# A change to a kernel

A Trainium2 kernel in raw Bass. Each change is traced through the code before it is run; then its result is given, and at the end why.

## The inputs

From the reference program:

~~~python
kernel_name = 'mk_adaln_attn_ffn_d1_seqx_r4_7770c5'
~~~

The reference program's inputs, by name, type and shape:

~~~text
x: float32 [2, 1024, 256]
fside_Bx2_0: float32 [2, 2]
condB_angle: float32 [2]
condB_zX: float32 [2]
condB_zY: float32 [2]
condB_zR: float32 [2]
L0_attn_WQ: float32 [256, 256]
L0_attn_bQ: float32 [256]
L0_attn_WK: float32 [256, 256]
L0_attn_bK: float32 [256]
L0_attn_WV: float32 [256, 256]
L0_attn_bV: float32 [256]
L0_attn_WO: float32 [16, 256]
L0_attn_bO: float32 [256]
L0_ffn_W_router: float32 [256, 8]
L0_ffn_b_router: float32 [8]
L0_ffn_W1: float32 [8, 256, 1024]
L0_ffn_b1: float32 [8, 1024]
L0_ffn_W2: float32 [8, 1024, 256]
L0_ffn_b2: float32 [8, 256]
~~~

## The kernel

This version passes the check below. Parts that the changes do not touch are left out, as marked.

~~~python
from contextlib import ExitStack
import concourse.bass as bass
import numpy as np
from concourse import mybir
ALU = mybir.AluOpType
ACT = mybir.ActivationFunctionType
AX_X = mybir.AxisListType.X
F32 = mybir.dt.float32
BF16 = mybir.dt.bfloat16
I32 = mybir.dt.int32
P = 128
NB, S, D = 2, 1024, 256
H, DH = 16, 16
E, FF = 8, 1024
SB = S // P
NBLK = NB * SB
DC = D // P
# ... lines 18 to 28 left out
PADW = 400
# ... lines 30 to 32 left out
KX = (D - 1) / S
KY = (S - 1) / D
SLOT_TILES = 2 * NB * S // P + E - 1
REGION = NB * S
HG = 4
NG = H // HG
# ... lines 39 to 47 stand in the diff
PART_SLOTS = 4
PROJ_BATCH = QK_CHUNKS + SB // 2
PROJECTION_WORDS = NB * S // P * H * (DH + 1) + 2 * 512 + PART_SLOTS * 3 * 256
ARENA = 37632
NEG = -1.0e30
CONST_PARTS = [("sheared", JB), ("row", SB), ("identity", P), ("mask_qk", P), ("mask_kq", P), ("before", P),
               ("lap_mid", P), ("lap_first", P), ("lap_last", P), ("lap_prev", P), ("lap_next", P),
               ("experts", E), ("tiles", SLOT_TILES), ("column", D), ("ones", P)]
CONST_AT, CONST_W = {}, 0
# ... lines 57 to 59 left out
def constants():
# ... lines 61 to 63 left out
    first, last = second.copy(), second.copy()
    first[1, 0] = 2
# ... lines 66 to 68 left out
    part = {
# ... lines 70 to 82 left out
class Steps:
    def __init__(self, eng, sem, base=0, hold=None):
        self.eng, self.sem, self.base, self.n = eng, sem, base, 0
        self.hold = hold or eng.wait_ge
    def mark(self, ins):
        ins.then_inc(self.sem, 1)
        self.n += 1
    def wait(self):
        self.hold(self.sem, self.base + self.n)
    def do(self, ins):
        self.mark(ins)
        self.wait()
def build(nc, x, shift, angle, zx, zy, zr, wq, bq, wk, bk, wv, bv, wo, bo, wr, br, w1, b1, w2, b2, consts, out):
    ctx = ExitStack()
    with ctx:
        def sb(name, shape, dt=F32):
            return ctx.enter_context(nc.sbuf_tensor(name, shape, dt))
        def sem(name):
            return ctx.enter_context(nc.semaphore(name))
        def dram(name, shape, dt=F32):
            return nc.dram_tensor(name, shape, dt, kind="Internal").ap()
# ... lines 104 to 113 left out
        def const(name):
            at, width = CONST_AT[name]
            return cst[:, at:at + width]
        ident = const("identity")
# ... lines 118 to 134 left out
        x1 = sb("x1", [P, NBLK, D])
# ... lines 136 to 139 left out
        ident_b = sb("ident_b", [P, P], BF16)
        mask_qk = sb("mask_qk", [P, P], BF16)
        mask_kq = sb("mask_kq", [P, P], BF16)
# ... lines 143 to 163 left out
        arena = sb("arena", [P, ARENA])
        def region(first=0):
            at = [first]
            def tile(shape, dt=F32):
                n = int(np.prod(shape))
                words = n if dt != BF16 else (n + 1) // 2
                flat = arena[:, at[0]:at[0] + words]
                at[0] += words
                assert at[0] <= ARENA, at[0]
                if dt != F32:
                    flat = flat.bitcast(dt)
                names = [f"a{i}" for i in range(len(shape))]
                if len(shape) == 1:
                    return flat
                return flat.rearrange(f"p ({' '.join(names)}) -> p {' '.join(names)}",
                                      **{n_: k for n_, k in zip(names, shape)})
            return tile
# ... lines 181 to 194 left out
        tile = region(ARENA - PROJECTION_WORDS)
        v_all = tile([NB, SB, H, DH + 1])
        resid = [tile([512]) for u in range(2)]
# ... lines 198 to 214 stand in the diff
        w1_all = tile([E, DC, FF])
        x_tile = tile([D])
        x_t = tile([DC, P])
# ... lines 218 to 225 left out
        psum = ctx.enter_context(nc.psum_tensor("psum", [P, 8, 512], F32))
        banks = [psum[:, i] for i in range(8)]
# ... lines 228 to 258 left out
        stack_in = sem("stack_in")
        v_ready = sem("v_ready")
        v_group_ready = sem("v_group_ready")
        scored = sem("scored")
        exp_done = sem("exp_done")
        pv_done = sem("pv_done")
        max_scored = sem("max_scored")
        max_read = sem("max_read")
        max_steps = sem("max_steps")
        neg_ready = sem("neg_ready")
        neg_parted = sem("neg_parted")
        neg_in = sem("neg_in")
        o_read = sem("o_read")
        z_turned = sem("z_turned")
        o_normed = sem("o_normed")
        x1_ready = sem("x1_ready")
        norm_steps = sem("norm_steps")
# ... lines 276 to 305 left out
        def warp_stages(eng):
# ... lines 307 to 315 left out
            with eng.Fori(0, SB // 4) as it:
                for i in range(2):
                    n = JB + 1 + i
                    yield "strip", 1, it * 2 + (i + 1), it * 2 + n, n % 2, it + n // 2
                    yield "taps", 0, it * 2 + i
            yield "project", 0
            with eng.Fori(SB // 2, SB) as it:
                yield "taps", 1, it
                yield "maxima", 0, it - SB // 2
# ... lines 325 to 382 stand in the diff
                for j in range(QK_CHUNKS):
                    kind, c, half = j // (2 * DC), j // 2 % DC, j % 2
                    sp.wait_ge(parts_ready, b * QK_CHUNKS + j + 1)
                    u = j % PART_SLOTS
                    sp.dma_start(qk_parts[kind, :, b * D + c * P:b * D + (c + 1) * P, half * 512:(half + 1) * 512]
# ... lines 388 to 390 left out
            def load_stack(n, g):
                if not isinstance(n, int) or n:
                    sp.wait_ge(stack_in, n * STACK_IN)
                for i, pair in enumerate(PRODUCTS):
                    for kind in range(2):
                        sp.dma_start(
                            stacks[i * DH:(i + 1) * DH, bass.ds(g, 1), kind].squeeze(1),
                            qk_parts[kind, pair[kind], bass.ds(n * (HG * DH), HG * DH)]
                            .rearrange("(h d) s -> d h s", h=HG)).then_inc(stack_in, 16)
# ... lines 400 to 403 left out
            for b in range(NB):
                sp.dma_start(padded_v[b, PAD_Y:PAD_Y + S, PAD_X:PAD_X + D], x[b]).then_inc(padded_done, 16)
# ... lines 406 to 417 left out
            for stage, b, *at in warp_stages(sp):
                if stage == "strip":
                    q, n, u, turn = at
# ... lines 421 to 439 left out
            def clear_pairs(part):
                rows = E * REGION // NG
# ... lines 442 to 444 left out
            def load_w1(e):
                sp.dma_start(w1_all[:, bass.ds(e, 1)].squeeze(1),
                             w1[bass.ds(e, 1)].squeeze(0).rearrange("(c p) f -> p c f", p=P)).then_inc(experts_in, 16)
            def load_w2(e):
                sp.dma_start(w2_all[:, e], w2[e].rearrange("(c p) d -> p c d", p=P)).then_inc(experts_in, 16)
# ... lines 450 to 474 stand in the diff
            for e in range(E - 4):
                load_w2(e)
            sp.wait_ge(slots_ready, NB)
# ... lines 478 to 480 left out
            def load_tile(t):
                sp.wait_ge(x_turned, t + 1)
                row = sp.value_load(tile_row[0:1, bass.ds(t, 1)], min_val=0, max_val=E * REGION - P)
                sp.dma_start(x_tile, pairs_x[bass.ds(row, P), :]).then_inc(x_in, 16)
            def load_home(t):
# ... lines 486 to 488 left out
                sp.dma_start(home_col[:], pair_home[bass.ds(row, P), :]).then_inc(home_in, 16)
# ... lines 490 to 512 left out
        def pool_hold(semaphore, value):
            nc.gpsimd.wait_ge(semaphore, value)
            nc.gpsimd.sem_inc(pool_held, 1)
# ... lines 516 to 567 left out
        def _(pool):
# ... lines 569 to 572 left out
            for stage, b, *at in warp_stages(pool):
                if stage == "strip":
                    q, n, u, turn = at
# ... lines 576 to 581 left out
                elif stage == "taps":
                    pair, = at
# ... lines 584 to 607 left out
                    with pool.If(beyond > 0):
                        for u in range(2):
                            steep_block(pool, b, pair * 2 + u, u, it)
            pool.wait_ge(xwT_done, NBLK + 2)
            g_ = nc.gpsimd
            g_.memset(v_group, 0.0).then_inc(v_cleared, 1)
            pool.wait_ge(v_cleared, 2)
            g_.memset(stacks[KROWS:KROWS + 3, :, 1], 1.0).then_inc(v_cleared, 1)
# ... lines 616 to 625 stand in the diff
                    for k in range(2):
                        g_.indirect_dma_start(pairs_x, bass.IndirectOffsetOnAxis(ap=x_index[:, k, i:i + 1], axis=0),
                                              du[:, i], None).then_inc(scattered, 16)
                for i in range(b * SB, (b + 1) * SB):
                    for k in range(2):
                        g_.indirect_dma_start(pair_home, bass.IndirectOffsetOnAxis(ap=x_index[:, k, i:i + 1], axis=0),
# ... lines 632 to 636 left out
            pool.wait_ge(pairs_cleared, 16 * (NG + 1))
# ... lines 638 to 645 left out
        def _(act):
# ... lines 647 to 657 left out
            act.dma_start(wo_rows[0:DH], wo).then_inc(weights_in, 16)
            act.dma_start(wo_rows[DH:DH + 1], bo.unsqueeze(0)).then_inc(weights_in, 16)
            act.dma_start(x1[:].rearrange("p (b i) d -> p b i d", b=NB),
                          x.rearrange("b (i p) d -> p b i d", p=P)).then_inc(weights_in, 16)
            for stage, b, *at in warp_stages(act):
                if stage == "strip":
                    q, n, u, turn = at
                    act.wait_ge(strip_stored[u], turn * 48 + 48)
                    for g in range(3):
                        k, half = g // 2, g % 2
# ... lines 668 to 672 left out
                elif stage == "taps":
                    pair, = at
                    steps = Steps(act, act_hats, pair * 4)
                    for u in range(2):
                        blk = pair * 2 + u
                        act.wait_ge(taps_landed[u], pair * 160 + 160)
# ... lines 679 to 688 left out
                        for ax in range(2):
                            h = hats[u][:, ax]
                            ins = nc.scalar.activation(h[:, 1], h[:, 3], ACT.Relu, bias=const("ones")[:, 0:1],
                                                       scale=-1.0)
                        ins.then_inc(hats_ready, 1)
                    for u in range(2):
                        blk = pair * 2 + u
                        act.wait_ge(warp_turned, blk + 1)
                        nc.scalar.activation(xwT[:, :, bass.ds(blk * P, P)],
                                             banks[6 + u][:, 0:D].rearrange("p (c q) -> p c q", c=DC),
                                             ACT.Copy).then_inc(xwT_done, 1)
                elif stage == "project":
                    act.wait_ge(weights_in, 16 * N_WEIGHTS)
                    for j in range(QK_CHUNKS):
                        kind, c, n = j // (2 * DC), j // 2 % DC, b * QK_CHUNKS + j
                        act.wait_ge(projected, b * PROJ_BATCH + j + 1)
                        if n >= PART_SLOTS:
# ... lines 706 to 741 stand in the diff
            def hidden(t):
                act.wait_ge(h_turned, t + 1)
                e = act.value_load(tile_expert[0:1, bass.ds(t, 1)], min_val=0, max_val=E - 1)
                for f in range(FC):
                    ins = nc.scalar.activation(hidden_t[:, f], banks[3 + f // 4][:, (f % 4) * P:(f % 4 + 1) * P],
# ... lines 747 to 752 left out
        def _(pe):
            pe.wait_ge(consts_in, 48)
            t_ = nc.tensor
            def chunk(bank, g, h, r):
                qb, kc, keys = chunk_of(r)
                head = bass.ds(h, 1)
                diagonal = qb // 4 == kc
                ins = t_.matmul(bank[:, 0:keys],
                                stacks[0:KROWS, bass.ds(g, 1), 0, head, qb * P:(qb + 1) * P].squeeze(1).squeeze(1),
                                stacks[0:KROWS, bass.ds(g, 1), 1, head, kc * 512:kc * 512 + keys].squeeze(1).squeeze(1),
                                start=True, stop=not diagonal)
                if diagonal:
                    at_ = qb * P - kc * 512
                    ins = t_.matmul(bank[:, at_:at_ + P], ident_b[:], mask_qk[:], start=False, stop=True)
                return ins
            def project_qk(bank, b, j):
                kind, c, half = j // (2 * DC), j // 2 % DC, j % 2
# ... lines 770 to 781 left out
            for stage, b, *at in warp_stages(pe):
                if stage == "strip":
                    q, n, u, turn = at
                    pe.wait_ge(band_landed[u], turn * 16 + 16)
                    for g in range(6):
                        k, half = g // 2, g % 2
# ... lines 788 to 792 left out
                        for r in range(4):
                            at_ = (4 * half + r) * PADW + x0
# ... lines 795 to 805 left out
                elif stage == "maxima":
                    h, = at
                    pe.wait_ge(stack_in, STACK_IN)
                    pe.wait_ge(masks_set, 3)
                    for r in range(CHUNKS // HG):
                        pe.wait_ge(max_read, h * (CHUNKS // HG) + (2 if r < 6 else r - 3))
                        chunk(banks[r % 6], 0, h, r).then_inc(max_scored, 1)
                elif stage == "project":
# ... lines 814 to 817 left out
                    if b:
                        pe.wait_ge(max_read, CHUNKS + 2)
                    for j in range(QK_CHUNKS):
                        project_qk(banks[j], b, j).then_inc(projected, 1)
                    for j in range(SB // 2):
                        pe.wait_ge(proj_read, b * QK_CHUNKS + j + 1)
                        project_v(banks[j], b, j).then_inc(projected, 1)
                    pe.wait_ge(proj_read, (b + 1) * QK_CHUNKS)
# ... lines 826 to 855 stand in the diff
                                        start=True, stop=True)
                elif what == "lap":
                    if last:
                        read("attend", min(i + 1, SB // 2 - 1))
# ... lines 860 to 869 left out
                elif what == "turn_du":
                    read("lap", i)
                    for m in range(2 * DC):
                        r, c = m // DC, m % DC
                        rows = du[:, b * SB + 2 * i + r]
# ... lines 875 to 881 left out
                elif what == "rank":
                    pe.wait_ge(chosen_ready, b + 1)
                    own = chosen[:, b * SB * E:(b + 1) * SB * E]
                    t_.matmul(bank[:, 0:SB * E], const("before"), own, start=True, stop=True)
                    ins = t_.matmul(bank[:, SB * E:2 * SB * E], const("ones"), own, start=True, stop=True)
# ... lines 887 to 943 stand in the diff
                    ins = t_.transpose(banks[2][:, c * P:(c + 1) * P], x_tile[:, c * P:(c + 1) * P], ident)
                ins.then_inc(x_turned, 1)
# ... lines 946 to 981 left out
            last = SLOT_TILES - 1
# ... lines 983 to 987 left out
        def _(dve):
# ... lines 989 to 1066 left out
            def rows_of(b):
# ... lines 1068 to 1101 left out
                dve.sem_inc(index_ready, 1)
# ... lines 1103 to 1117 left out
            dve.sem_inc(strips_turned, 12)
            dve.sem_inc(index_ready, 1)
            dve.sem_inc(strip_act, 3)
            dve.sem_inc(strip_dve, 3)
# ... lines 1122 to 1135 stand in the diff
            def what_it_leaves(b, j):
                kind, c, n = j // (2 * DC), j // 2 % DC, b * QK_CHUNKS + j
                dve.wait_ge(first_parts, n + 1)
# ... lines 1139 to 1150 left out
            def largest(bank, h, r):
                qb, kc, keys = chunk_of(r)
                return v.reduce_max(max_parts[:, kc, bass.ds(h * SB + qb, 1)], bank[:, 0:keys], AX_X)
            steps.do(v.memset(max_parts, -3.0e38))
            for stage, b, *at in warp_stages(dve):
                if stage == "strip":
                    q, n, u, turn = at
                    dve.wait_ge(strip_stored[u], turn * 48 + 48)
                    for g in range(3, 6):
                        k, half = g // 2, g % 2
                        w = XBLOCKS[k][1]
                        dve.wait_ge(strips_turned, n * 6 + g + 13)
                        v.tensor_copy(strip[u][0:w, k, 4 * half:4 * half + 4],
                                      banks[g][0:w, :].rearrange("p (r q) -> p r q", r=4)).then_inc(strip_dve, 1)
# ... lines 1165 to 1175 left out
                elif stage == "taps":
                    pair, = at
                    st = Steps(dve, warp_dve, pair * 10)
# ... lines 1179 to 1190 left out
                elif stage == "maxima":
                    h, = at
                    for r in range(CHUNKS // HG):
                        dve.wait_ge(max_scored, h * (CHUNKS // HG) + r + 1)
                        largest(banks[r % 6], h, r).then_inc(max_read, 1)
                elif stage == "project":
# ... lines 1197 to 1216 left out
                    dve.sem_inc(v_ready, 1)
            dve.wait_ge(xwT_done, NBLK + 2)
            steps.do(v.memset(z, 0.0))
            dve.wait_ge(max_read, CHUNKS + 2)
            lg, hot_1, hot_2, cand, both, pos = (rt[:, i] for i in range(6))
# ... lines 1222 to 1240 stand in the diff
                    v.tensor_copy(nr, bank[0:HG * SB, 0:P]).then_inc(max_read, 1)
                    dve.wait_ge(max_read, use + 3)
                    if not isinstance(n, int) or n:
                        dve.wait_ge(neg_in, n * 48)
                    st.do(v.tensor_copy(parts_[:, 0], nr))
                    st.do(v.tensor_tensor(nr, nr, parts_[:, 0], ALU.subtract))
# ... lines 1247 to 1272 stand in the diff
                        dve.sem_inc(x1_ready, SB)
                elif what == "lap":
                    rows = du[:, b * SB + 2 * i:b * SB + 2 * i + 2]
                    v.scalar_tensor_tensor(out=rows, in0=bank.rearrange("p (i d) -> p i d", i=2),
                                           scalar=z_cols[:, 1, b:b + 1], in1=rows, op0=ALU.mult,
                                           op1=ALU.add).then_inc(max_read, 1)
                elif what == "turn_du":
                    v.tensor_copy(du_t[i % 2].rearrange("p r c q -> p (r c q)"), bank).then_inc(max_read, 1)
                elif what == "logits":
                    v.tensor_tensor(lg[:, b * SB + 2 * i:b * SB + 2 * i + 2],
                                    bank[:, 0:2 * E].rearrange("p (i e) -> p i e", e=E),
                                    br_row[:].unsqueeze(1).broadcast_to([P, 2, E]), ALU.add).then_inc(max_read, 1)
                    if i == SB // 2 - 1:
                        dve.wait_ge(max_read, use + 3)
                        choose(b)
                elif what == "rank":
                    place(b, bank)
                    dve.sem_inc(max_read, 1)
                    dve.sem_inc(slots_ready, 1)
                elif what == "turn_b1":
                    v.tensor_copy(b1_cols.rearrange("p e f -> p (e f)"), bank[:, 0:E * FC]).then_inc(max_read, 1)
# ... lines 1294 to 1302 left out
            def choose(b):
# ... lines 1304 to 1319 left out
                dve.sem_inc(chosen_ready, 1)
            def place(b, bank):
# ... lines 1322 to 1324 left out
                before, cand_, idx_ = cand[:, own], cand[:, own], route[:, 6, own]
# ... lines 1326 to 1329 left out
                steps.do(v.tensor_tensor(pos[:, own], rank, before, ALU.add))
                stt(both[:, own], const("experts").unsqueeze(1).broadcast_to([P, SB, E]), float(REGION), pos[:, own],
                    ALU.mult, ALU.add)
                for k, hot in enumerate((hot_1, hot_2)):
                    tt(cand_, hot[:, own], both[:, own], ALU.mult)
# ... lines 1335 to 1349 stand in the diff
            ts(ex[:, 0], ex[:, 0], float(P - 1), ALU.add, 1.0 / P, ALU.mult)
            floor(ex[:, 1], ex[:, 0], ex_i[:], ex[:, 2])
            steps.do(v.tensor_copy(ex[:, 3], ex[:, 1]))
            for e in range(1, E):
                tt(ex[:, 3, e:e + 1], ex[:, 3, e - 1:e], ex[:, 3, e:e + 1], ALU.add)
            dve.wait_ge(pairs_cleared, 16 * (NG + 1))
# ... lines 1356 to 1367 left out
            dve.sem_inc(tiles_ready, 1)
# ... lines 1369 to 1373 left out
            def x_out(t):
                dve.wait_ge(x_turned, t + 2)
                v.tensor_copy(x_t, banks[2][:, 0:D].rearrange("p (c q) -> p c q", c=DC)).then_inc(x_t_ready, 1)
            def h_out(t):
                dve.wait_ge(h_made, t + 1)
                v.tensor_copy(h_tile.rearrange("p (a q) -> p a q", a=2), psum[:, 0:2]).then_inc(h_ready, 1)
# ... lines 1380 to 1408 left out
def kernel(**inputs):
# ... lines 1410 to 1413 left out
    for name in _INS:
        a = np.ascontiguousarray(inputs[name])
        arrays[name] = a
        args.append(nc.dram_tensor(name, a.shape, mybir.dt.from_np(a.dtype), kind="ExternalInput").ap())
    arrays["constants"] = constants()
    args.append(nc.dram_tensor("constants", arrays["constants"].shape, F32, kind="ExternalInput").ap())
    args.append(nc.dram_tensor("result", (NB, S, D), F32, kind="ExternalOutput").ap())
# ... lines 1421 to 1423 left out
~~~

## The check

Each version is built for the chip and then run in the instruction-level simulator with its race detector on. The run must end, and the outputs must be finite and agree with the reference within bounds. A version can fail by a data race, a semaphore race, a deadlock, NaN or inf, wrong values, a read of memory that it has not written, or a refusal by the build. The simulator fills memory that was never written with NaN and refuses most reads of bytes that still belong to an earlier tile. The race detector takes semaphore waits and drains, with what follows from them, as order. Queue order serves between TensorE's matmuls and transposes, except in the row-tile case below; on another engine it does not order a compute instruction's write after an earlier compute instruction's read, whatever the distance. It also counts as data races, when nothing orders them, two engines on one PSUM bank and 32-partition quadrant, reads included; two matmuls from different row tiles of one tiling mode into one bank and quadrant; and two Pool instructions in which different Q7 cores both read or both write the same 16 partitions, the cores being counted from each operand's start partition. A wait on an engine's compute instruction covers its earlier compute instructions. Most reads of SBUF or PSUM bytes last written under another tensor's name are refused, padding included.

## Change 1, to the kernel above

~~~diff
--- before.py
+++ after.py
@@ -39,9 +39,18 @@
 PRODUCTS = [(0, 0), (0, 1), (0, 2), (1, 0), (1, 1), (2, 0)]
 KROWS = DH * len(PRODUCTS)
 CHUNKS = HG * 12
-KEY_BLOCKS = [0, 4, 5, 6, 7, 1, 2, 3]
-CHUNKS_BEFORE = ([2] * 8 + [2, 2, 2, 1] * SB)[:26] + [0] * (SB * HG - 26)
-TURN_UNIT = 26
+STEPS = [(1, 0), (1, 7), (1, 1), (1, 6), (1, 2), (1, 5), (1, 3), (1, 4), (0, 0), (0, 3), (0, 1), (0, 2)]
+NS = len(STEPS)
+LATE_AT = 27648
+HALF_ENDS = {7: 1, 11: 0}
+SCORE_BANKS = 3
+OUT_BANK = 3
+SIDE_BANK = 4
+EARLY_PAIRS = {8: [(0, 7), (1, 7)], 9: [(0, 0), (1, 0)], 10: [(0, 1), (1, 1)], 11: [(0, 5), (1, 5)]}
+LATE_PAIRS = {0: [(0, 4), (1, 4)], 1: [(0, 2), (1, 2)], 2: [(0, 6), (1, 6)], 3: [(0, 9), (1, 9)],
+              4: [(0, 8), (1, 8)], 5: [(0, 3), (1, 3)], 6: [(0, 10), (1, 10)], 7: [(0, 11), (1, 11)]}
+LAST_PAIR = (1, 11)
+TURN_STEP = 8
 STACK_IN = 16 * 2 * len(PRODUCTS)
 N_WEIGHTS = 3 + 2 + 1 + 2 + 1 + 6
 QK_CHUNKS = 2 * DC * S // 512
@@ -198,17 +207,17 @@
         parts = [tile([3, 512], BF16) for u in range(PART_SLOTS)]
         tile = region()
         stacks = tile([NG, 2, HG, S], BF16)
-        probs = [[tile([S]) for h in range(HG)] for u in range(2)]
-        v_group = tile([SB, HG, 32])
+        probs = [[tile([512]) for h in range(HG)] for u in range(2)]
+        v_group = tile([2, SB, HG, 32])
         neg_max = tile([HG * SB])
         neg_rows = tile([P])
         neg_parts = tile([3, P], BF16)
-        o_group = tile([S])
+        o_group = tile([2, 512])
         normed = tile([4 * HG, DH + 1])
         inverse = tile([4 * HG])
         head_sum = tile([4, DH + 1])
         z = tile([NB, SB, DH + 1])
-        z_t = tile([S])
+        z_t = region(LATE_AT)([S])
         max_parts = region(ARENA - PROJECTION_WORDS - 2 * HG * SB)([2, HG * SB])
         du_t = [z_t[:, u * 512:(u + 1) * 512].rearrange("p (r c q) -> p r c q", r=2, c=DC) for u in range(2)]
         tile = region()
@@ -325,58 +334,58 @@
             yield "project", 1
         ROUTE_PLAN = [("lap", 0), ("lap", 1), ("lap", 2), ("lap", 3), ("turn_du", 0), ("turn_du", 1), ("logits", 0),
                       ("turn_du", 2), ("logits", 1), ("turn_du", 3), ("logits", 2), ("logits", 3), ("rank", 0)]
-        def side_plan(last, chunks, project):
-            plan = [[] for _ in range(SB * HG)]
-            i = 0
-            for unit in range(SB * HG):
-                for _ in range(CHUNKS_BEFORE[unit] if chunks else 0):
-                    plan[unit].append(("chunk", i))
-                    i += 1
-            if last:
-                plan[2 * HG - 1] += [("sum", 0), ("sum", 1)]
-            if project:
-                plan[3 * HG - 1] += [("turn_z", 0), ("turn_z", 1)]
-                plan[4 * HG - 1] += [("attend", k) for k in range(4)]
-            if chunks:
-                plan[TURN_UNIT] += [("turn_max", 0)]
+        def attention_plan():
+            plan = [[[] for _ in STEPS] for _ in range(2 * NG)]
+            for n in range(2 * NG):
+                at = plan[n]
+                for s in range(NS):
+                    if n == 0 and s in LATE_PAIRS:
+                        early = [pair for t in sorted(EARLY_PAIRS) for pair in EARLY_PAIRS[t]]
+                        at[s] += [("pair", early[s], 1)] + [("pair", p, 1) for p in LATE_PAIRS[s]]
+                    elif n + 1 < 2 * NG and s in LATE_PAIRS:
+                        at[s] += [("pair", p, n + 1) for p in LATE_PAIRS[s]]
+                    elif n + 2 < 2 * NG and s in EARLY_PAIRS:
+                        at[s] += [("pair", p, n + 2) for p in EARLY_PAIRS[s]]
+                if n + 1 < 2 * NG:
+                    at[TURN_STEP].append(("turn_max", 0, n + 1))
+                at[10].insert(0, ("sum", 1, n))
+                if n:
+                    at[2].insert(0, ("sum", 0, n - 1))
+                if n == NG:
+                    for i, s in ((0, 3), (1, 4)):
+                        at[s].append(("turn_z", i, 0))
+                    for i, s in ((0, 5), (1, 6), (2, 7), (3, 8)):
+                        at[s].append(("attend", i, 0))
+                if n == 2 * NG - 1:
+                    for (what, i), s in zip(ROUTE_PLAN, (1, 2, 3, 4, 5, 6, 6, 7, 7, 8, 8, 9, 11)):
+                        at[s].append((what, i, 0))
             return plan
-        def uses_of(plan):
-            return sum(map(len, plan))
+        ATTENTION = attention_plan()
+        FIRST_USE = CHUNKS + 1
+        LAST_USES = FIRST_USE + sum(len(uses) for at in ATTENTION for uses in at)
+        LAST_PLAN = ([("sum", 0, 2 * NG - 1), ("turn_z", 0, 1), ("turn_z", 1, 1)] + [("attend", k, 1) for k in range(4)]
+                     + [("turn_b1", 0, 1)] + [(what, i, 1) for what, i in ROUTE_PLAN])
+        LAST_RING = [4, 6, 5, 7, 0, 1, 2, 3]
+        USE_OF = {}
+        for n_, at_ in enumerate(ATTENTION):
+            for uses_ in at_:
+                for what_ in uses_:
+                    USE_OF[what_] = FIRST_USE + len(USE_OF)
+        for what_ in LAST_PLAN:
+            USE_OF[what_] = FIRST_USE + len(USE_OF)
+        assert USE_OF["sum", 0, 2 * NG - 1] == LAST_USES
+        USE_OF["turn_max", 0, 0] = CHUNKS
+        def side_banks(use):
+            if use >= LAST_USES:
+                return LAST_RING[(use - LAST_USES) % len(LAST_RING)]
+            return SIDE_BANK + 2 * (use % 2)
+        def uses_read_before(use):
+            if use >= LAST_USES:
+                return LAST_USES + max(use - LAST_USES - len(LAST_RING) + 1, 0)
+            return use - 1
         def chunk_of(r):
             qb, kc = (r, 0) if r < 4 else (4 + (r - 4) // 2, (r - 4) % 2)
             return qb, kc, min((qb + 1) * P - kc * 512, 512)
-        PLAN = side_plan(True, True, False)
-        FIRST_PLAN = side_plan(False, True, False)
-        NEXT_PLAN = side_plan(True, True, True)
-        END_PLAN = side_plan(True, False, False)
-        for step, use in enumerate(ROUTE_PLAN):
-            END_PLAN[min(9 + step, SB * HG - 1) if step < len(ROUTE_PLAN) - 1 else SB * HG - 1].append(use)
-        def attention_groups(eng):
-            m = CHUNKS + 1
-            yield 0, 0, 1, m, FIRST_PLAN, True
-            m += uses_of(FIRST_PLAN)
-            with eng.Fori(1, NG - 1) as g:
-                yield g, g, g + 1, (g - 1) * uses_of(PLAN) + m, PLAN, False
-            m += uses_of(PLAN) * (NG - 2)
-            yield NG - 1, NG - 1, 0, m, PLAN, False
-            m += uses_of(PLAN)
-            yield NG, 0, 1, m, NEXT_PLAN, False
-            m += uses_of(NEXT_PLAN)
-            with eng.Fori(1, NG - 1) as g:
-                yield g + NG, g, g + 1, (g - 1) * uses_of(PLAN) + m, PLAN, False
-            m += uses_of(PLAN) * (NG - 2)
-            yield 2 * NG - 1, NG - 1, None, m, END_PLAN, False
-        LAST_PLAN = ([("sum", 0), ("sum", 1), ("turn_z", 0), ("turn_z", 1)] + [("attend", k) for k in range(4)]
-                     + [("turn_b1", 0)] + ROUTE_PLAN)
-        LAST_BANKS = 8
-        def side_bank(last, use):
-            return (banks[(6 + use) % LAST_BANKS], LAST_BANKS) if last else (banks[6 + use % 2], 2)
-        def uses_until(plan, what):
-            return [use for unit in plan for use in unit].index(what) + 1
-        def z_batch(n):
-            return 0 if isinstance(n, int) and n <= NG or not isinstance(n, int) and n.max_val <= NG else 1
-        LAST_USES = (CHUNKS + 1 + uses_of(FIRST_PLAN) + uses_of(PLAN) * 2 * (NG - 2) + uses_of(PLAN)
-                     + uses_of(NEXT_PLAN) + uses_of(END_PLAN))
         @block.sync
         def _(sp):
             def store_parts(b):
@@ -450,25 +459,25 @@
             sp.wait_ge(homes_set, 1)
             sp.dma_start(pair_home.rearrange("(q p) one -> q (p one)", p=P), no_home).then_inc(pairs_cleared, 16)
             store_neg(0, 0)
-            with sp.Fori(0, NG - 1) as g:
+            for g in range(NG - 1):
                 store_neg(g + 1, g + 1)
-                sp.wait_ge(pv_done, (g + 1) * SB + 2)
+                sp.wait_ge(pv_done, (g + 1) * NS)
                 load_stack(g + NG, g)
                 clear_pairs(g)
             store_neg(NG, 0)
-            sp.wait_ge(pv_done, NG * SB + 2)
+            sp.wait_ge(pv_done, NG * NS)
             load_stack(2 * NG - 1, NG - 1)
             clear_pairs(NG - 1)
             load_w2(E - 1)
-            with sp.Fori(1, NG) as g:
+            for g in range(1, NG):
                 store_neg(g + NG, g)
-                sp.wait_ge(pv_done, (g + NG) * SB + 2)
+                sp.wait_ge(pv_done, (g + NG) * NS)
                 for i in range(2):
                     load_w1(g * 2 - 2 + i)
             sp.wait_ge(v_group_ready, 2 * NG)
             for e in (E - 3, E - 2):
                 load_w2(e)
-            sp.wait_ge(pv_done, 2 * NG * SB + 2)
+            sp.wait_ge(pv_done, 2 * NG * NS)
             for e in (E - 2, E - 1):
                 load_w1(e)
             sp.wait_ge(x1_ready, NBLK)
@@ -616,10 +625,12 @@
             pool.wait_ge(v_cleared, 3)
             def groups_of_v(b):
                 pool.wait_ge(v_ready, b + 1)
-                with pool.Fori(0, NG) as g:
-                    pool_hold(pv_done, (g + b * NG) * SB + 2)
-                    g_.tensor_copy(v_group[:, :, :, 0:DH + 1],
-                                   v_all[:, b, :, bass.ds(g * HG, HG)]).then_inc(v_group_ready, 1)
+                for g in range(NG):
+                    n = b * NG + g
+                    if n >= 2:
+                        pool.wait_ge(pv_done, (n - 1) * NS)
+                    g_.tensor_copy(v_group[:, n % 2, :, :, 0:DH + 1],
+                                   v_all[:, b, :, g * HG:(g + 1) * HG]).then_inc(v_group_ready, 1)
             def scatter(b):
                 pool.wait_ge(slots_ready, b + 1)
                 for i in range(b * SB, (b + 1) * SB):
@@ -706,36 +717,39 @@
                             act.wait_ge(parts_stored[j % PART_SLOTS], 16 * (n // PART_SLOTS))
                         nc.scalar.activation(parts[j % PART_SLOTS][:, 0], banks[j], ACT.Identity,
                                              bias=bqk[:, kind, c:c + 1]).then_inc(first_parts, 1)
-            def exponentials(n, j):
-                kt = KEY_BLOCKS[j]
-                act.wait_ge(pv_done, n * SB + (j + 1))
-                for h in range(HG):
-                    act.wait_ge(scored, n * (SB * HG) + (j * HG + h + 1))
-                    slot = (j * HG + h) % 2
-                    nc.scalar.activation(
-                        probs[j % 2][h][:, kt * P:S],
-                        psum[:, 2 * slot:2 * slot + 2].rearrange("p a q -> p (a q)")[:, kt * P:S],
-                        ACT.Exp, scale=DH ** -0.5).then_inc(exp_done, 1)
-            def copy_output(n):
-                act.wait_ge(pv_done, n * SB + (SB + 2))
-                act.wait_ge(o_normed, n + 1)
-                nc.scalar.activation(o_group.rearrange("p (a q) -> p a q", a=2), psum[:, 4:6],
-                                     ACT.Copy).then_inc(o_read, 1)
+            def exponential(n, s, h):
+                half, kt = STEPS[s]
+                at = n * NS + s
+                turn = at * HG + h
+                q0 = max(kt * P - half * 512, 0)
+                if at >= 2:
+                    act.wait_ge(pv_done, at - 1)
+                act.wait_ge(scored, turn + 1)
+                nc.scalar.activation(probs[at % 2][h][:, q0:512], banks[turn % SCORE_BANKS][:, q0:512],
+                                     ACT.Exp, scale=DH ** -0.5).then_inc(exp_done, 1)
+            def copy_output(n, half):
+                drain = 2 * n + 1 - half
+                act.wait_ge(pv_done, n * NS + (NS if half == 0 else 8))
+                if drain >= 2:
+                    act.wait_ge(o_normed, drain - 1)
+                nc.scalar.activation(o_group[:, half], banks[OUT_BANK], ACT.Copy).then_inc(o_read, 1)
             def scale(b):
                 act.wait_ge(x1_ready, SB * (b + 1))
                 nc.scalar.activation(du[:, b * SB:(b + 1) * SB].rearrange("p i d -> p (i d)"),
                                      x1[:, b * SB:(b + 1) * SB].rearrange("p i d -> p (i d)"), ACT.Identity,
                                      bias=z_cols[:, 4, b:b + 1], scale=z_cols[:, 3, b:b + 1]).then_inc(scaled, 1)
             act.wait_ge(z_ready, 2)
-            for n, _, _, _, plan, first in attention_groups(act):
-                if plan is END_PLAN:
+            for n in range(2 * NG):
+                if n == 2 * NG - 1:
                     scale(0)
-                exponentials(n, 0)
-                if not first:
-                    copy_output(n - 1)
-                for j in range(1, SB):
-                    exponentials(n, j)
-            copy_output(2 * NG - 1)
+                for s in range(NS):
+                    for h in range(HG):
+                        exponential(n, s, h)
+                        if h == 2 and s == 8:
+                            copy_output(n, 1)
+                        if h == 2 and s == 0 and n:
+                            copy_output(n - 1, 0)
+            copy_output(2 * NG - 1, 0)
             scale(1)
             act.wait_ge(gap_ready, 1)
             nc.scalar.activation(route[:, 1], route[:, 0], ACT.Exp).then_inc(gap_exp, 1)
@@ -826,30 +840,31 @@
                     pe.wait_ge(v_ready, b + 1)
             pe.wait_ge(masks_set, 3)
             pe.wait_ge(xwT_done, NBLK + 2)
-            def side(n, g, first_use, use, what, i):
-                last = isinstance(n, int) and n == 2 * NG
-                b = 1 if last else 0
-                plan = [LAST_PLAN] if last else END_PLAN
-                bank, again = side_bank(last, use)
-                pe.wait_ge(max_read, first_use + max(use - again + 1, 0) + 2)
+            def side(what, i, m):
+                use = USE_OF[what, i, m]
+                last = use >= LAST_USES
+                b = m
+                bank = banks[side_banks(use)]
+                pe.wait_ge(max_read, uses_read_before(use) + 2)
                 def read(what_, i_):
-                    pe.wait_ge(max_read, first_use + uses_until(plan, (what_, i_)) + 2)
-                if what == "chunk":
-                    ins = chunk(bank, g, i // (CHUNKS // HG), i % (CHUNKS // HG))
+                    pe.wait_ge(max_read, USE_OF[what_, i_, b] + 1 + 2)
+                if what == "pair":
+                    pair, r = i
+                    for k in range(2):
+                        ins = chunk(banks[side_banks(use) + k], m % NG, 2 * pair + k, r)
                 elif what == "turn_max":
-                    pe.wait_ge(neg_ready, n + 1)
+                    pe.wait_ge(neg_ready, m + 1)
                     ins = t_.transpose(bank[0:HG * SB, 0:P], neg_max, ident)
                 elif what == "sum":
-                    pe.wait_ge(o_read, n + 1)
+                    pe.wait_ge(o_read, 2 * m + 1 - i + 1)
                     for k in range(4):
-                        at_ = (4 * i + k) * P
-                        ins = t_.transpose(bank[:, k * P:(k + 1) * P], o_group[:, at_:at_ + P], ident)
+                        ins = t_.transpose(bank[:, k * P:(k + 1) * P], o_group[:, i, k * P:(k + 1) * P], ident)
                 elif what == "turn_z":
-                    pe.wait_ge(o_normed, n + 1)
+                    pe.wait_ge(o_normed, 2 * NG * (b + 1))
                     for k in range(4):
-                        ins = t_.transpose(bank[0:DH + 1, k * P:(k + 1) * P], z[:, z_batch(n), 4 * i + k], ident)
+                        ins = t_.transpose(bank[0:DH + 1, k * P:(k + 1) * P], z[:, b, 4 * i + k], ident)
                 elif what == "attend":
-                    pe.wait_ge(z_turned, z_batch(n) + 1)
+                    pe.wait_ge(z_turned, b + 1)
                     for k in range(2):
                         at_ = (2 * i + k) * P
                         ins = t_.matmul(bank[:, k * D:(k + 1) * D], z_t[0:DH + 1, at_:at_ + P], wo_rows[:],
@@ -887,57 +902,61 @@
                 elif what == "turn_b1":
                     ins = t_.transpose(bank[:, 0:E * FC], b1_rows[:], const("identity")[0:E * FC, 0:E * FC])
                 ins.then_inc(max_scored, 1)
-            def weighted(n, j, half):
-                kt = KEY_BLOCKS[j]
-                if half:
-                    pe.wait_ge(exp_done, n * (SB * HG) + (HG * (j + 1) + 2))
-                    if j == 0:
-                        pe.wait_ge(o_read, n + 1)
-                        pe.wait_ge(v_group_ready, n + 1)
+            def weighted(n, s):
+                half, kt = STEPS[s]
+                at = n * NS + s
+                q0 = max(kt * P - half * 512, 0)
+                first, last = kt == 0, s in HALF_ENDS
+                pe.wait_ge(exp_done, (at + 1) * HG)
+                if first:
+                    pe.wait_ge(v_group_ready, n + 1)
+                    if 2 * n + 1 - half:
+                        pe.wait_ge(o_read, 2 * n + 1 - half)
+                for h in range(HG):
+                    ins = t_.matmul(banks[OUT_BANK][32 * h:32 * h + 32, q0:512], v_group[:, n % 2, kt, h],
+                                    probs[at % 2][h][:, q0:512], start=first, stop=last)
+                ins.then_inc(pv_done, 1)
+            def score(n, s, h):
+                half, kt = STEPS[s]
+                g = n % NG
+                turn = (n * NS + s) * HG + h
+                if turn >= SCORE_BANKS:
+                    pe.wait_ge(exp_done, turn - SCORE_BANKS + 1)
                 q0 = max(kt * P, half * 512)
-                for h in range(HG):
-                    ins = t_.matmul(banks[4 + half][32 * h:32 * h + 32, q0 - half * 512:512],
-                                    v_group[:, kt, h], probs[j % 2][h][:, q0:(half + 1) * 512],
-                                    start=j == 0, stop=j == SB - 1)
-                if half == 0 or kt >= SB // 2:
-                    ins.then_inc(pv_done, 1)
-            def score(n, g, j, h):
-                kt = KEY_BLOCKS[j]
-                unit = j * HG + h
-                pe.wait_ge(exp_done, n * (SB * HG) + (unit + 1))
-                for half in range(kt // 4, 2):
-                    q0 = max(kt * P, half * 512)
-                    bank = banks[2 * (unit % 2) + half]
-                    diagonal = q0 == kt * P
-                    ins = t_.matmul(bank[:, q0 - half * 512:512],
-                                    stacks[0:KROWS + 3, bass.ds(g, 1), 1, h, kt * P:(kt + 1) * P].squeeze(1),
-                                    stacks[0:KROWS + 3, bass.ds(g, 1), 0, h, q0:(half + 1) * 512].squeeze(1),
-                                    start=True, stop=not diagonal)
-                    if diagonal:
-                        at_ = kt * P - half * 512
-                        ins = t_.matmul(bank[:, at_:at_ + P], ident_b[:], mask_kq[:], start=False, stop=True)
+                bank = banks[turn % SCORE_BANKS]
+                diagonal = q0 == kt * P
+                ins = t_.matmul(bank[:, q0 - half * 512:512],
+                                stacks[0:KROWS + 3, g, 1, h, kt * P:(kt + 1) * P],
+                                stacks[0:KROWS + 3, g, 0, h, q0:(half + 1) * 512], start=True, stop=not diagonal)
+                if diagonal:
+                    at_ = kt * P - half * 512
+                    ins = t_.matmul(bank[:, at_:at_ + P], ident_b[:], mask_kq[:], start=False, stop=True)
                 ins.then_inc(scored, 1)
-            side(0, 0, CHUNKS, 0, "turn_max", 0)
+            side("turn_max", 0, 0)
             pe.wait_ge(v_cleared, 3)
-            for n, g, following, uses, plan, first in attention_groups(pe):
+            before = None
+            for n in range(2 * NG):
                 pe.wait_ge(neg_in, n * 48 + 48)
-                if following is not None:
-                    pe.wait_ge(stack_in, n * STACK_IN + 2 * STACK_IN)
-                use = 0
-                for j in range(SB):
-                    for h in range(HG):
-                        for what, i in plan[j * HG + h]:
-                            side(n + 1 if what == "turn_max" else n, following, uses, use, what, i)
-                            use += 1
-                        score(n, g, j, h)
-                        if h % 2 and (j or not first):
-                            half = 1 - h // 2
-                            if half or KEY_BLOCKS[j - 1] < SB // 2:
-                                weighted(n if j else n - 1, (j - 1) % SB, half)
-            for half in (1, 0):
-                weighted(2 * NG - 1, SB - 1, half)
-            for use, (what, i) in enumerate(LAST_PLAN):
-                side(2 * NG, None, LAST_USES, use, what, i)
+                for s in range(NS):
+                    uses = ATTENTION[n][s]
+                    if s == 0 and n + 1 < 2 * NG:
+                        pe.wait_ge(stack_in, (min(n + 2, 2 * NG - 1) + 1) * STACK_IN)
+                    score(n, s, 0)
+                    for use in uses[:1]:
+                        side(*use)
+                    score(n, s, 1)
+                    score(n, s, 2)
+                    if before is not None:
+                        weighted(*before)
+                    before = n, s
+                    for use in uses[1:2]:
+                        side(*use)
+                    score(n, s, 3)
+                    for use in uses[2:]:
+                        side(*use)
+            weighted(*before)
+            for use in LAST_PLAN:
+                side(*use)
             def turn_x(t):
                 pe.wait_ge(x_in, t * 16 + 16)
                 for c in range(DC):
@@ -1122,14 +1141,10 @@
             dve.sem_inc(strip_stored[0], 48)
             dve.sem_inc(strip_stored[1], 48)
             dve.sem_inc(warp_mixed, 2)
-            dve.sem_inc(exp_done, 2)
-            dve.sem_inc(pv_done, 2)
             dve.sem_inc(max_read, 2)
-            dve.sem_inc(o_read, 1)
             dve.sem_inc(x_turned, 1)
             dve.sem_inc(h_ready, 1)
             dve.sem_inc(y_ready, 1)
-            dve.sem_inc(o_normed, 1)
             for o, name in ((ident_b, "identity"), (mask_qk, "mask_qk"), (mask_kq, "mask_kq")):
                 v.tensor_copy(o[:], const(name)).then_inc(masks_set, 1)
             dve.sem_inc(xwT_done, 2)
@@ -1222,19 +1237,23 @@
             def negate(n):
                 Steps(dve, max_steps, n * 4).do(v.tensor_tensor(neg_max, max_parts[:, 0], max_parts[:, 1], ALU.max))
                 v.tensor_scalar(neg_max, neg_max, -1.0, None, ALU.mult).then_inc(neg_ready, 1)
-            def side(n, first_use, k, what, i):
-                use = first_use + k
-                last = isinstance(n, int) and n == 2 * NG
-                b = 1 if last else 0
-                bank, _ = side_bank(last, k)
+            def side(what, i, m):
+                use = USE_OF[what, i, m]
+                n = b = m
+                at = side_banks(use)
+                bank = banks[at]
                 if what == "lap" and i == 0:
                     react(b)
                 dve.wait_ge(max_scored, use + 1)
-                if what == "chunk":
-                    largest(bank, i // (CHUNKS // HG), i % (CHUNKS // HG)).then_inc(max_read, 1)
-                    if i == CHUNKS - 1:
+                if what == "pair":
+                    pair, r = i
+                    qb, kc, keys = chunk_of(r)
+                    part = max_parts[:, kc].rearrange("p (h q) -> p h q", h=HG)
+                    v.reduce_max(part[:, 2 * pair:2 * pair + 2, qb], psum[:, at:at + 2, 0:keys],
+                                 AX_X).then_inc(max_read, 1)
+                    if i == LAST_PAIR:
                         dve.wait_ge(max_read, use + 3)
-                        negate(n + 1)
+                        negate(m)
                 elif what == "turn_max":
                     st = Steps(dve, max_steps, n * 4 + 1)
                     nr, parts_ = neg_rows[0:HG * SB], neg_parts[0:HG * SB]
@@ -1247,26 +1266,25 @@
                     st.do(v.tensor_copy(parts_[:, 1], nr))
                     v.tensor_tensor(parts_[:, 2], nr, parts_[:, 1], ALU.subtract).then_inc(neg_parted, 1)
                 elif what == "sum":
-                    st = Steps(dve, norm_steps, (n - 1) * 5 + 3 * i)
+                    turn = 2 * n + 1 - i
+                    st = Steps(dve, norm_steps, turn * 2)
+                    if turn:
+                        dve.wait_ge(o_normed, turn)
                     o = bank.rearrange("p (k c) -> p k c", c=32)
                     st.do(v.reciprocal(inverse, o[:, :, DH]))
                     v.tensor_tensor(normed, o[:, :, 0:DH + 1], inverse.unsqueeze(2).broadcast_to([P, 4 * HG, DH + 1]),
                                     ALU.mult).then_inc(max_read, 1)
                     dve.wait_ge(max_read, use + 3)
                     st.do(v.tensor_reduce(head_sum, normed.rearrange("p (k h) d -> p k d h", h=HG), AX_X, ALU.add))
-                    zb = z[:, z_batch(n), 4 * i:4 * i + 4]
-                    ins = v.tensor_tensor(zb, zb, head_sum, ALU.add)
-                    if i:
-                        ins.then_inc(o_normed, 1)
-                    else:
-                        st.do(ins)
+                    zb = z[:, n // NG, 4 * i:4 * i + 4]
+                    v.tensor_tensor(zb, zb, head_sum, ALU.add).then_inc(o_normed, 1)
                 elif what == "turn_z":
                     v.tensor_copy(z_t[0:DH + 1, i * 512:(i + 1) * 512], bank[0:DH + 1, :]).then_inc(max_read, 1)
                     if i:
                         dve.wait_ge(max_read, use + 3)
                         dve.sem_inc(z_turned, 1)
                 elif what == "attend":
-                    rows = x1[:, z_batch(n) * SB + 2 * i:z_batch(n) * SB + 2 * i + 2]
+                    rows = x1[:, b * SB + 2 * i:b * SB + 2 * i + 2]
                     v.tensor_tensor(rows, rows, bank.rearrange("p (i d) -> p i d", i=2), ALU.add).then_inc(max_read, 1)
                     if i == 3:
                         dve.wait_ge(max_read, use + 3)
@@ -1335,15 +1353,13 @@
                     steps.do(v.tensor_reduce(idx_, cand_, AX_X, ALU.add))
                     steps.do(v.tensor_copy(x_index[:, k, own], idx_))
             negate(0)
-            side(0, CHUNKS, 0, "turn_max", 0)
-            for n, g, following, uses, plan, first in attention_groups(dve):
-                use = 0
-                for unit in plan:
-                    for what, i in unit:
-                        side(n + 1 if what == "turn_max" else n, uses, use, what, i)
-                        use += 1
-            for use, (what, i) in enumerate(LAST_PLAN):
-                side(2 * NG, LAST_USES, use, what, i)
+            side("turn_max", 0, 0)
+            for at_ in ATTENTION:
+                for uses in at_:
+                    for use in uses:
+                        side(*use)
+            for use in LAST_PLAN:
+                side(*use)
             gap, e_gap, m1, m2, w_1, w_2, _, den = (route[:, i] for i in range(8))
             tt(gap, m2, m1, ALU.subtract)
             dve.sem_inc(gap_ready, 1)
~~~

### Trace

1. The diff, in order.
 - Constants: 12 `STEPS` (half, key block) replace 8 key blocks. Score banks are 0–2, the output bank 3, side pairs 4/5 and 6/7.
 - Arena: `probs` is halved, `v_group` doubled, `o_group` becomes [2, 512], `z_t` moves to 27648.
 - Plans: `ATTENTION`, `USE_OF`, `LAST_RING`; maxima now go two heads per use.
 - SP: loops unrolled, `pv_done` counted in NS = 12.
 - Pool: double-buffered `v_group`; `pool_hold` replaced by a plain wait.
 - ACT: `exponential` per step, `copy_output` per half.
 - PE: `side`, `weighted`, `score` and the main loop.
 - DVE: initial increments of `exp_done`, `pv_done`, `o_read`, `o_normed` removed; `side` rewritten.

2. Arena words. `stacks` 0–16384, `probs` 2·4·512 to 20480, `v_group` 2·8·4·32 = 2048 to 22528. Then 32, 128 and 192 reach 22880, `o_group` 23904, `normed`/`inverse`/`head_sum` 24260, `z` 24532. `z_t` is 27648–28672. `max_parts` begins at 37632−8448−64 = 29120. Nothing overlaps here, and the arena does not grow.

3. Is anything live still under the moved `v_group`? Pool's memset follows `pool.wait_ge(xwT_done, NBLK + 2)`, the end of the warp's turns. The warp tiles' own addresses are left out, so a projection operand there cannot be excluded, but nothing printed places one there. The memset covers both buffers, and `v_cleared` waits to 3 precede the copies, so the padded columns 17..31 hold zeros.

4. Scores. turn = at·4+h, bank turn%3. Turns 0, 1, 2 need no wait; turn 3 waits `exp_done` 1, so bank 0 has been read. The last, turn 383, waits 381, meaning turn 380 on the same bank is done. The diagonal test `q0 == kt * P` holds for (1,4): 512 = 512, but not for (1,0): 512 ≠ 0. The exponential reads `[q0:512]`, exactly what was written.

5. `probs[at % 2]`: at = 2 waits `pv_done` 1, so step 0's products are finished; at = 95 waits 94. `weighted` waits `(at + 1) * HG`, all four heads.

6. Output bank 3. Half 1 spans steps 0–7, half 0 spans 8–11, and both begin with kt = 0 and q0 = 0, so `start` writes the whole bank row. Later blocks add over a subset. The four heads land in quadrants 32h, and by the Trainium skill's PSUM page a `first_mm` clears only the quadrants written, so the heads do not disturb each other.

7. Does bank 3 get overwritten before ACT copies it? Half 1 of n waits `o_read` 2n, half 0 waits 2n+1; for n = 0 these are none and 1. ACT's drains run 2n (half 1), then 2n+1. `o_group[:, half]` was last read by drain−2's transposes, and `o_normed >= drain - 1` lies behind DVE's use of them. The removed initial increments agree with these new bases.

8. Can PE and ACT block each other here? At s = 8 PE issues score(8,2), then weighted(7). ACT runs exponential(8,2), then waits `pv_done` n·12+8, which weighted(7) supplies. weighted(8) comes in step 9 and needs that copy, which ACT then delivers. At n's step 0 weighted(n−1,11) likewise follows score 2, and the copy of half 0 follows exponential h = 2. weighted(n,0) appears in step 1. This closes.

9. Side uses. `turn_max` for 0 is use 48 on bank 4 and waits `max_read` 47+2; chunk 46 on bank 4 is then read. Use 49 goes to 6/7 and waits 48+2. In general use−2, the previous one of the same pair, has been read. PE and DVE iterate `ATTENTION` in the same order: PE splits uses[0], [1], [2:] without permuting. Chunk maxima in the warp use banks r%6; project 1 waits `CHUNKS + 2`, and its own banks are released by `proj_read` and `v_ready`.

10. Pairs. EARLY r = 7,0,1,5 and LATE r = 4,2,6,9,8,3,10,11 cover all 12, each with both pairs. n = 0 does eight early plus sixteen late for m = 1. Its steps 8–11 begin m = 2. Would m = 2's early maxima overwrite m = 1's before `negate`? (1,11) is the last item at step 7; DVE waits `use + 3` and `negate`'s first op is a `do` that waits. Only then come step 8's reductions. The input [P,2,keys] gives [P,2] at h = 2·pair, matching the h·8+qb layout.

11. Stack loads. n = 0 waits for three, n = 1 four, n = 2 five. The fifth follows `pv_done` 12, issued in n = 1, step 0. n = 4 waits seven: load 6 follows `pv_done` 36, issued in n = 3. n = 5 waits eight: load 7 follows 48, issued in n = 4. `store_neg(4, 0)` needs `turn_max` 4 from n = 3, step 8, and is issued before SP waits 48. No cycle. `load_stack` overwrites group g only after all of n = g's scores, since the wait on PE covers earlier PE work. w1 pairs 0/1 enter stack 0 after n = 4 the same way.

12. `v_group` copy n waits `pv_done` (n−1)·12, the end of n−2, the last user of that buffer. Dropping `pool_hold` removes `pool_held` increments; any consumer of it is in left-out lines, so this stays unverified.

13. Normalisation: turn = 2n+1−i runs 0, 1, 2… in plan order; two `do` steps each, base turn·2, so counts meet. `o_normed >= turn` protects `inverse`, `normed`, `head_sum` and z. turn_z for batch 0 waits 8: sum(0,3) is at n = 4, step 2, turn_z at step 3. Batch 1 waits 16, given by the first `LAST_PLAN` use.

14. `z_t` and `du_t` share words. DVE's turn_du writes only after `max_scored` of a later PE instruction than the attend reads. turn_z of batch 1 likewise follows logits of batch 0. This closes. SP's w2 loads after `x1_ready` touch addresses left out; `z_t` moved up by 44 words from its old 27604.

15. Last ring 4,6,5,7,0,1,2,3: the first use waits `LAST_USES + 2`, and the last `weighted` waited every exponential, freeing 0–2. Bank 3 is free once sum(0,7) waited `o_read` 16. The eighth reuse waits the first's read.

16. Operands: the widest new access is the `v_group` memset with four free dims, contiguous; the Trainium skill's SBUF page gives a 4-D operand layout with partitions counted separately. DVE's two-bank reduce has one PSUM input.

17. No printed line yields a fault. The riskiest new access is the reuse of the single output bank 3, closed by `pe.wait_ge(o_read, 2 * n + 1 - half)`. What remains is hidden: warp tile addresses under the earlier `v_group` memset and any `pool_held` consumer. The forecast is a pass.

Verdict before the run: it passes the check (chance of passing: 78 in 100).

### Result

The version passed the check. It also gave the right result on a Trainium2 chip.

## Why change 1 passed

A near version failed with a data race:

~~~text
RaceCondition: Single-core race (core 0)
WRITE(arena) without proper synchronization with prior op WRITE(arena) which is DVE instruction #608, but this WRITE is only synchronized with DVE instructions through #607.
Prior Instruction I-9382 : DVE TensorReduce wait:S[max_scored]>=176 out=[dt.float32@arena_set+29142:[[37632, 128], [8, 2]]] in=[dt.float32@psum_set+3072:[[4096, 128], [512, 2], [1, 512]]] op=AluOpType.max axis=AxisListType.X  update:S[max_read]++1
Current Instruction I-9384 : DVE TensorCopy wait:S[max_scored]>=177 out=[dt.float32@arena_set+28692:[[37632, 17], [1, 512]]] in=[dt.float32@psum_set+2048:[[4096, 17], [1, 512]]]  update:S[max_read]++1
~~~

From that version to this one:

~~~diff
--- before.py
+++ after.py
@@ -42,5 +42,5 @@
 STEPS = [(1, 0), (1, 7), (1, 1), (1, 6), (1, 2), (1, 5), (1, 3), (1, 4), (0, 0), (0, 3), (0, 1), (0, 2)]
 NS = len(STEPS)
-LATE_AT = 28180
+LATE_AT = 27648
 HALF_ENDS = {7: 1, 11: 0}
 SCORE_BANKS = 3
~~~

The new schedule, like the old `NEXT_PLAN`, interleaves writes of batch 0's `z_t` with maxima being built in `max_parts`, and no wait separates two neighbouring writes. They are safe only because their arena words are disjoint. `z_t = region(LATE_AT)([S])` with `LATE_AT = 27648` holds words 27648 up to 28672. `max_parts` holds 29120 up to 29184, so 448 words lie between them.

In the near version `LATE_AT = 28180` moved the end of `z_t` to 29204, across all 64 words of `max_parts`. The message names the pair. I-9382 is use 175, `("pair", (1, 8), 5)`: head 2 and query block 6 give 16 + 6 = 22, hence 29142. I-9384 is use 176, `turn_z` with `i` = 1, writing 512 words from 28692, which is 28180 + 512. It waits only on `max_scored`, so the reduce one instruction earlier is not known to be finished. The rule is in the check's wording and the message: on DVE only waits and drains, with what follows from them, count as order, and queue order does not. The overlap is also a real overwrite, since maxima for group 5 would be lost on 17 partitions (consequence not run).

Before the change, `z_t` began at 27604 and ended at 28628, also below `max_parts`. The reuses of bank 3 and `o_group` are closed by their `o_read` and `o_normed` waits.

The trace in hindsight. The forecast was right. Step 2 decided it: it put `z_t` at 27648–28672 and `max_parts` from 29120, the placement whose loss makes the near version race; both recount correctly. Step 17 ranked output bank 3 as riskiest instead.

One false step, 10: "(1,11) is the last item at step 7". At `n == NG` the list there ends with `("attend", 2, 0)`; the conclusion stands, because the wait and `negate` hang on the pair itself. Step 15 is worded loosely: the wait on the first use's read comes at the ninth use of `LAST_PLAN`, which is the first reuse of the ring, not the eighth.

Steps 3, 12 and 14 left doubts on unprinted lines: warp tile addresses, consumers of `pool_held`, the `w2` addresses. The pass shows that none of them fails in this run.

To carry over. When hand-placed tiles in one arena move and the schedule interleaves their writers, add up each tile's end as well as its start against every tile live then. Two neighbouring DVE writes to shared words need a wait or an explicit drain between them.
